# A change to a kernel

A Trainium2 kernel in raw Bass. Each change is traced through the code before it is run; then its result is given, and at the end why.

## The inputs

From the reference program:

~~~python
kernel_name = 'mk_xattn_ffn_d4_seqx_r8_b044a9'
~~~

The reference program's inputs, by name, type and shape:

~~~text
x: float32 [16, 128, 128]
ctx_512: float32 [16, 77, 64]
L0_xattn_Wq: float32 [128, 128]
L0_xattn_bq: float32 [128]
L0_xattn_Wk: float32 [64, 128]
L0_xattn_bk: float32 [128]
L0_xattn_Wv: float32 [64, 128]
L0_xattn_bv: float32 [128]
L0_xattn_Wo: float32 [128, 128]
L0_xattn_bo: float32 [128]
L0_ffn_wr: float32 [128, 8]
L0_ffn_br: float32 [8]
L0_ffn_w1: float32 [8, 128, 512]
L0_ffn_b1: float32 [8, 512]
L0_ffn_w2: float32 [8, 512, 128]
L0_ffn_b2: float32 [8, 128]
L1_xattn_Wq: float32 [128, 1024]
L1_xattn_Wk: float32 [64, 1024]
L1_xattn_Wv: float32 [64, 1024]
L1_xattn_Wo: float32 [1024, 128]
L1_xattn_bo: float32 [128]
L1_ffn_w1: float32 [128, 512]
L1_ffn_b1: float32 [512]
L1_ffn_w2: float32 [512, 128]
L1_ffn_b2: float32 [128]
L2_xattn_ln1_g: float32 [128]
L2_xattn_ln1_b: float32 [128]
L2_xattn_ln2_g: float32 [128]
L2_xattn_ln2_b: float32 [128]
L2_xattn_a1_wq: float32 [16, 128, 32]
L2_xattn_a1_wk: float32 [16, 128, 32]
L2_xattn_a1_wv: float32 [16, 128, 32]
L2_xattn_a1_li1_w: float32 [512, 128]
L2_xattn_a1_li1_b: float32 [128]
L2_xattn_a1_lnx_g: float32 [128]
L2_xattn_a1_lnx_b: float32 [128]
L2_xattn_a1_lny_g: float32 [128]
L2_xattn_a1_lny_b: float32 [128]
L2_xattn_a1_ln3_g: float32 [128]
L2_xattn_a1_ln3_b: float32 [128]
L2_xattn_a1_li2_w: float32 [128, 512]
L2_xattn_a1_li2_b: float32 [512]
L2_xattn_a1_li3_w: float32 [512, 128]
L2_xattn_a1_li3_b: float32 [128]
L2_xattn_a2_wq: float32 [16, 128, 32]
L2_xattn_a2_wk: float32 [16, 64, 32]
L2_xattn_a2_wv: float32 [16, 64, 32]
L2_xattn_a2_li1_w: float32 [512, 128]
L2_xattn_a2_li1_b: float32 [128]
L2_xattn_a2_lnx_g: float32 [128]
L2_xattn_a2_lnx_b: float32 [128]
L2_xattn_a2_lny_g: float32 [64]
L2_xattn_a2_lny_b: float32 [64]
L2_xattn_a2_ln3_g: float32 [128]
L2_xattn_a2_ln3_b: float32 [128]
L2_xattn_a2_li2_w: float32 [128, 512]
L2_xattn_a2_li2_b: float32 [512]
L2_xattn_a2_li3_w: float32 [512, 128]
L2_xattn_a2_li3_b: float32 [128]
L2_ffn_rw1: float32 [128, 128]
L2_ffn_rb1: float32 [128]
L2_ffn_rw2: float32 [128, 8]
L2_ffn_rb2: float32 [8]
L2_ffn_we1: float32 [8, 128, 512]
L2_ffn_be1: float32 [8, 512]
L2_ffn_we2: float32 [8, 512, 128]
L2_ffn_be2: float32 [8, 128]
L3_xattn_Wq: float32 [128, 128]
L3_xattn_Wkv: float32 [256, 64]
L3_xattn_Wo: float32 [128, 128]
L3_ffn_W1: float32 [8, 128, 512]
L3_ffn_W2: float32 [8, 512, 128]
L3_ffn_Wg: float32 [128, 8]
L3_ffn_bg: float32 [8]
~~~

## The kernel

This version passes the check below. Parts that the changes do not touch are left out, as marked.

~~~python
import concourse.bass as bass
import concourse.mybir as mybir
from contextlib import ExitStack
F32 = mybir.dt.float32
BF16 = mybir.dt.bfloat16
U32 = mybir.dt.uint32
ALU = mybir.AluOpType
ACT = mybir.ActivationFunctionType
AX = mybir.AxisListType
B, S, D = 16, 128, 128
CT, CD = 77, 64
CP = 80
H = 16
E, F = 8, 512
FC = F // 128
GB = 4
NG = B // GB
GT = GB * S
BANK = 512
LN_EPS = 1e-5
ROUND8 = 1.5 * 2.0 ** 15
ROUND2 = 1.5 * 2.0 ** 21
LENT_FROM = E * F
ROUND0 = 2.0 ** 23
STAGE = 640
MOE_STAGE = 512
# ... lines 27 to 31 left out
    return out, at
def weight_tables():
# ... lines 34 to 40 stand in the diff
        "L0m": [("w1", E * F), ("w2", E * F)],
        "L2m": [("w1", E * F), ("w2", E * F)],
        "L3m": [("w1", E * F), ("w2", E * F)],
# ... lines 44 to 49 left out
COLS, N_COLS = table([("L1b1", FC), ("a1b2", FC), ("a2b2", FC), ("L2rb1", 1),
                      ("a1xg", 1), ("a1xb", 1), ("a1yg", 1), ("a1yb", 1), ("a13g", 1), ("a13b", 1),
# ... lines 52 to 58 stand in the diff
def sorted_tiles(k):
    return (k * HB * S + E * (S - 1)) // S
# ... lines 61 to 64 left out
def batches_of(g):
    return list(range(GB * g, GB * g + GB))
def group(g):
    return slice(GB * g, GB * g + GB)
# ... lines 69 to 75 left out
        self.engine, self.seen = engine, {}
    def wait_ge(self, sem, value):
        if self.seen.get(sem.num, 0) < value:
            self.seen[sem.num] = value
            self.engine.wait_ge(sem, value)
class Tally:
    def __init__(self):
        self.n = 0
    def one(self):
        self.n += 1
        return 1
# ... lines 87 to 93 stand in the diff
        self.nc, self.x_in, self.ctx_in, self.weights_in = nc, x_in, ctx_in, weights_in
        self.pairs_in, self.cols_in, self.wide_in, self.x_out = pairs_in, cols_in, wide_in, x_out
        self.WT, self.bias_in = weight_tables(), bias_in
        def sb(name, shape, dt):
            return es.enter_context(nc.sbuf_tensor(name, shape, dt))
        def sem(name):
            return es.enter_context(nc.semaphore(name))
# ... lines 101 to 110 left out
        self.xn = sb("xn", [128, 2, GB, D], F32)
# ... lines 112 to 117 left out
        self.moments = sb("moments", [128, B, 2], F32)
        self.rstd, self.shift = sb("rstd", [128, B], F32), sb("shift", [128, B], F32)
# ... lines 120 to 131 left out
        self.psum = es.enter_context(nc.psum_tensor("psum", [128, 8, BANK], F32))
# ... lines 133 to 159 left out
        self.stage_done = sem("stage_done")
        self.filled, self.scored = sem("filled"), sem("scored")
# ... lines 162 to 174 stand in the diff
        self.ctx_normed = sem("ctx_normed")
# ... lines 176 to 179 left out
        self.shift_ready = sem("shift_ready")
        self.head_rows_copied, self.keys_repeated = sem("head_rows_copied"), sem("keys_repeated")
        self.keys_spread = [sem(f"keys_spread{i}") for i in range(2)]
# ... lines 183 to 189 stand in the diff
        for name in LOADS:
            step = STAGE if name in WEIGHTS_IN else MOE_STAGE
            for a in range(0, self.WT[name][1], step):
                self.chunks.append((name, a, min(step, self.WT[name][1] - a)))
# ... lines 194 to 199 left out
    def carve(self, at, n, dt=F32):
        v = self.area[:, at:at + n]
        return v if dt == F32 else v.bitcast(dt)
    def col(self, name, i=0, n=1):
        return self.cols[:, COLS[name][0] + i:COLS[name][0] + i + n]
# ... lines 205 to 209 left out
    def w(self, name, part, i=0, n=None):
        dest = self.dest[WEIGHTS_IN[name]]
        a, m = self.WT[name][0][part]
        n = m if n is None else n
        return dest[:, 0, a + i:a + i + n], dest[:, 1, a + i:a + i + n]
# ... lines 215 to 224 left out
    def emptied_at(self, key):
        t = self.turn[key]
        return self.emptied[t % 4], t // 4 + 1
    def added_after(self, R):
        return NG * (R.number + 1)
    def number_of(self, stage):
        return STAGES.index(stage)
# ... lines 232 to 242 left out
HF_AT = 8192
HL_AT = HF_AT + 2 * 2048
RT_AT = HL_AT + 2 * 1024
PW_AT = HL_AT + 2 * 1024
BASE_AT = PM_AT
assert PW_AT + 20 * 512 <= AREA and BASE_AT + 2048 <= HF_AT
class Normed:
    def __init__(self, src, dst, gain, shift, number, twice=False, also=None, stored=False):
        self.src, self.dst, self.twice, self.also, self.stored, self.number = src, dst, twice, also, stored, number
        self.gain, self.shift = (v.unsqueeze(1).broadcast_to([128, GB, D]) for v in (gain, shift))
        self.steps = 3
    def group(self, g):
        return self.dst[:, group(g), :]
class Attention:
    def __init__(self, K, name, number, hd, residual, gain=None, bias=None, keys_from_x=False, bo=None, context=None,
                 prepare=None, late=None, affine0=0):
        self.affine0 = affine0
        self.name, self.number, self.hd, self.residual, self.gain, self.bias = name, number, hd, residual, gain, bias
        self.keys_from_x, self.bo = keys_from_x, bo
        self.prepare, self.late = prepare, late
# ... lines 263 to 268 left out
        self.scale = float(hd) ** -0.5
# ... lines 270 to 308 left out
    def __init__(self, K, name, number, order, residual, bq=None, bk=None, bv=None, bo=None, late=None):
        self.name, self.number, self.order, self.residual, self.late = name, number, order, residual, late
        self.bq, self.bk, self.bv, self.bo = bq, bk, bv, bo
        self.scale = 8.0 ** -0.5
# ... lines 313 to 346 left out
class FeedForward:
    def __init__(self, K, name, wname, act_fn, source, accumulate, b1, b2, gain=None, pwl=False, add_source=False,
                 base_loaded=False, split0=0, affine0=0):
        self.split0, self.affine0 = split0, affine0
        self.name, self.wname, self.act_fn, self.source, self.accumulate = name, wname, act_fn, source, accumulate
        self.b1, self.b2, self.gain, self.pwl = b1, b2, gain, pwl
        self.add_source, self.base_loaded = add_source, base_loaded
# ... lines 354 to 361 stand in the diff
        self.name, self.number, self.tile0, self.act_fn = name, number, tile0, act_fn
        self.wr, self.br, self.router_hidden, self.k = K.wd(wr), K.wd(br), router_hidden, k
        self.b1, self.b2, self.add_normed, self.context_too = b1, b2, add_normed, context_too
        self.NT = NT = sorted_tiles(k)
        self.chunks, self.where = [], {}
        for half in range(HALVES):
# ... lines 368 to 376 left out
        self.normed = K.carve(0, B * D).rearrange("p (b d) -> p b d", b=B)
# ... lines 378 to 380 left out
        self.HF = [K.carve(HF_AT + F * i, F) for i in range(self.n_hidden)]
        self.HL = [K.carve(HL_AT + F // 2 * i, F // 2, BF16) for i in range(self.n_hidden)]
# ... lines 383 to 405 left out
        self.w1, self.w2 = ([K.moe[h][p] for h in range(2)] for p in range(2))
# ... lines 407 to 415 left out
        return sum(m for _, _, m in self.chunks[:n])
    def in_half(self, n):
        half, a, m = self.chunks[n]
        return slice(a - self.NT * half, a - self.NT * half + m)
    def context_steps(self, tile):
        if not (self.context_too and 0 <= tile - self.NT < 3 * NG):
            return None, None
        g, step = divmod(tile - self.NT, 3)
        return (g if step == 0 else None), (g if step == 2 else None)
def tensor_program(K, pe):
    sem = Waiter(pe)
    turns, fills, scored, hidden_n, contracted = Tally(), Tally(), Tally(), Tally(), Tally()
    xn, stages = Tally(), Tally()
# ... lines 429 to 435 left out
        K.turn[key] = t
# ... lines 437 to 440 left out
        K.fill[key] = fills.n
# ... lines 442 to 463 left out
    def attention(A):
# ... lines 465 to 476 left out
        def project(g, kind, tile):
# ... lines 478 to 481 left out
            if kind == "q":
                tokens_ready(g)
                terms = three(A.qw[0][:, c], A.qw[1][:, c], K.xT_hi[:, xs], K.xT_lo[:, xs])
            elif A.keys_from_x:
                tokens_ready(g, keys=True)
                terms = three(A.kw[0][:, c], A.kw[1][:, c], K.yT_hi[:, xs], K.yT_lo[:, xs])
            else:
                cg = A.ctx_t[:, group(g), 0:CT]
                terms = [(A.kw[0][:, c], cg), (A.kw[1][:, c], cg)]
            filled(products(bank[:, 0:n], terms), name, kind, g, tile)
        def values(b):
            g, j = b // GB, b % GB
            for a, n in A.value_parts():
# ... lines 495 to 497 left out
                if A.keys_from_x:
                    tokens_ready(g, keys=True)
                    yh, yl = (v[:, g % 2, S * j:S * j + S] for v in (K.yT_hi, K.yT_lo))
                    terms = [(yh, A.vw[0][:, c]), (yl, A.vw[0][:, c]), (yh, A.vw[1][:, c])]
# ... lines 502 to 509 left out
        def row_maxima(b, banks):
            g, j = b // GB, b % GB
            Q, KT = A.QTs[g % 2], A.KTs[g % 2]
# ... lines 513 to 522 left out
        def key_scores(b):
            g, j, s = b // GB, b % GB, b % 2
            Q, KT = A.QTs[g % 2], A.KTs[g % 2]
# ... lines 526 to 591 left out
        before, after = A.first_jobs()
# ... lines 593 to 619 left out
    def dense(A):
# ... lines 621 to 679 left out
        def outputs(b):
# ... lines 681 to 685 left out
            for half in range(2):
                n = 2 * b + half
                sem.wait_ge(K.exp_done, A.half0 + n + 1)
                terms = []
# ... lines 690 to 703 left out
        def out_project(b):
            bank = take(name, "out", b)
            sem.wait_ge(*K.emptied_at((name, "t", b)))
            terms = [(A.OT[:, 0], A.ow[0]), (A.OT[:, 1], A.ow[0]), (A.OT[:, 0], A.ow[1])]
# ... lines 708 to 740 left out
    def feed_forward(N):
# ... lines 742 to 746 left out
        def hidden(g):
            xs = g % 2
            for c in range(FC):
                a = 128 * c
                bank = take(name, "h", g, c)
                sem.wait_ge(K.w_split, K.w_last[N.wname])
                if N.gain is None:
                    sem.wait_ge(*K.emptied_at((name, "x", g)))
                else:
                    sem.wait_ge(K.affine_split, N.affine0 + g + 1)
                filled(products(bank, three(N.w1[0][:, a:a + 128], N.w1[1][:, a:a + 128], K.xT_hi[:, xs], K.xT_lo[:, xs])),
                       name, "h", g, c)
# ... lines 759 to 769 stand in the diff
                ins = products(bank[:, D * j:D * j + D], terms)
# ... lines 771 to 782 left out
    def routed(R):
# ... lines 784 to 788 left out
        def g_route(g):
            src, key = K.xT[:, g % 2], (name, "x", g)
            if R.router_hidden is not None:
# ... lines 792 to 794 left out
                src, key = R.RT[g % 2], (name, "rh", g)
# ... lines 796 to 819 left out
        xn.n = xn0 + NG
        def turn_chunk(n):
            _, a, m = R.chunks[n]
# ... lines 823 to 828 left out
        def load_experts(half):
            sem.wait_ge(K.experts_w, HALVES * R.number + half + 1)
            _, values = K.nc.values_load_multi_w_load_instructions(
# ... lines 832 to 847 left out
        bank_of = {}
# ... lines 849 to 864 left out
        for tile in range(HALVES * NT + 2):
# ... lines 866 to 874 left out
            _, turned = R.context_steps(tile)
# ... lines 876 to 886 left out
    attention(K.L2a2)
    feed_forward(K.L2f2)
    routed(K.L2m)
    dense(K.L3x)
    routed(K.L3m)
# ... lines 892 to 898 stand in the diff
    def end():
        act.drain().then_inc(K.stage_done, stages.one())
    def split_weights(n, lent=0):
# ... lines 902 to 905 left out
        act.activation(K.halves_of(n)[0], K.stage[:, n % 2, 0:m], ACT.Copy).then_inc(K.w_copied, w_copies.one())
    def copy_hi(out, bank, key, bias=None):
# ... lines 908 to 913 left out
    def stacked_hi(n, bank, key, ring, users):
        if len(users) >= 2:
            sem.wait_ge(*K.emptied_at(users[-2]))
        copy_hi(ring[len(users) % 2][:, 0:n], bank, key)
# ... lines 918 to 923 stand in the diff
        sem.wait_ge(K.load_small, 48)
# ... lines 925 to 930 left out
    def attention(A):
        name, hd = A.name, A.hd
        begin()
        if A.late is not None:
            sem.wait_ge(K.results_saved[1], A.late.saved)
# ... lines 936 to 997 left out
        before, after = A.first_jobs()
# ... lines 999 to 1020 left out
    def dense(A):
        name = A.name
        begin()
        if A.late is not None:
            sem.wait_ge(K.results_saved[1], A.late.saved)
# ... lines 1026 to 1031 left out
            ins.then_inc(K.head_rows_set, 1)
        def keys_hi(g):
# ... lines 1034 to 1047 stand in the diff
            copy_hi(K.xT_hi[:, g % 2], bank_of((name, "x", g)), (name, "x", g))
        def repeat_keys(g):
# ... lines 1050 to 1056 left out
        def queries_hi(g):
            if g >= 1:
                sem.wait_ge(K.queries_out, 16 * (NG * A.order + g))
# ... lines 1060 to 1081 left out
        def exponentials(b, half):
# ... lines 1083 to 1086 left out
            act.activation(A.PF[n % 4], K.psum[:, 2 * half:2 * half + 2, :].rearrange("p k n -> p (k n)")[:, 0:5 * S],
                           ACT.Exp, scale=A.scale).then_inc(K.exp_done, exps.one())
        def turn_outputs(b):
            if b >= 1:
                sem.wait_ge(K.filled, K.fill[name, "out", b - 1])
            copy_hi(A.OT[:, 0], bank_of((name, "t", b))[:, 0:128], (name, "t", b), A.bv)
# ... lines 1093 to 1099 stand in the diff
        queries_hi(0)
        values(0)
        for b in range(B + 4):
# ... lines 1103 to 1110 left out
            if 0 <= b - 1 < B:
                turn_maxima(b - 1)
# ... lines 1113 to 1119 stand in the diff
                    queries_hi(ahead)
# ... lines 1121 to 1126 left out
    def feed_forward(N):
        name = N.name
        begin()
        def group_turned(g):
            xs, key = g % 2, (name, "x", g)
            bank = bank_of(key)
            if N.gain is None:
                if g >= 2:
                    sem.wait_ge(K.filled, K.fill[name, "h", g - 2, FC - 1])
# ... lines 1136 to 1140 left out
            act.activation(K.xT[:, xs], bank, ACT.Identity, bias=N.gain[1],
                           scale=N.gain[0]).then_inc(K.emptied[K.turn[key] % 4], 1)
            sem.wait_ge(*K.emptied_at(key))
            if g >= 2:
# ... lines 1145 to 1155 stand in the diff
                    interpolands_of(g, c)
                    continue
                key = (name, "h", g, c)
                sem.wait_ge(K.filled, K.fill[key])
                if g >= 2:
# ... lines 1161 to 1167 stand in the diff
                    group_turned(g + 1)
# ... lines 1169 to 1174 stand in the diff
    def routed(R):
# ... lines 1176 to 1183 left out
        def g_route(g):
# ... lines 1185 to 1190 left out
            act.activation(R.RT[g % 2], bank_of(key), ACT.Silu,
                           bias=K.col(R.router_hidden[1])).then_inc(K.emptied[K.turn[key] % 4], 1)
# ... lines 1193 to 1204 left out
        def load_experts(half):
            sem.wait_ge(K.load_bias, 16 * FC * len(EXPERT_BIAS))
            sem.wait_ge(K.experts_b, HALVES * R.number + half + 1)
            _, values = K.nc.values_load_multi_w_load_instructions(
# ... lines 1209 to 1211 left out
        def turn_chunk(n):
            _, _, m = R.chunks[n]
# ... lines 1214 to 1217 left out
        def hidden(tile):
# ... lines 1219 to 1225 left out
            else:
                for c in range(FC):
                    cs = slice(128 * c, 128 * c + 128)
                    ins = act.activation(R.HF[u][:, cs], bank[:, cs], R.act_fn,
                                         bias=K.expert_bias[R.b1][c][:, bass.ds(at_b[tile], 1)])
# ... lines 1231 to 1240 left out
        for tile in range(HALVES * NT + 2):
# ... lines 1242 to 1248 left out
            _, turned = R.context_steps(tile)
# ... lines 1250 to 1267 left out
def vector_program(K, dve):
    sem = Waiter(dve)
    hi, xn, norms, stats, affines, stages = Tally(), Tally(), Tally(), Tally(), Tally(), Tally()
    recips, ones_set, chain, p_split, scaled = Tally(), Tally(), Tally(), Tally(), Tally()
    hidden_split, knots, rounded, base_added = Tally(), Tally(), Tally(), Tally()
# ... lines 1273 to 1278 left out
    def bank_of(key):
        return K.work[K.turn[key] % 4]
    def empty(ins, key):
        ins.then_inc(K.emptied[K.turn[key] % 4], 1)
    def chained(ins):
        ins.then_inc(K.routed, chain.one())
        sem.wait_ge(K.routed, chain.n)
    def norm_stats(src, g, parts=slice(0, 128)):
# ... lines 1287 to 1292 left out
        ins.then_inc(K.moments_ready, norms.one())
        return norms.n
    def norm_apply(src, g, out, number):
        sem.wait_ge(K.rstd_ready, number)
        for i, b in enumerate(batches_of(g)):
# ... lines 1298 to 1303 stand in the diff
        if bias is None:
            ins = dve.tensor_tensor(out, bank, high, ALU.subtract)
        else:
            ins = dve.scalar_tensor_tensor(out, bank, bias, high, ALU.add, ALU.subtract)
        empty(ins, key)
# ... lines 1309 to 1315 left out
    def start():
        for n in range(2):
            high, low = K.halves_of(n)
            sem.wait_ge(K.w_copied, n + 1)
# ... lines 1320 to 1333 left out
    def attention(A):
        name, L, hd = A.name, A.L, A.hd
        number = {}
# ... lines 1337 to 1342 left out
        N = A.prepare
# ... lines 1344 to 1366 left out
        def g_norm(g):
            if g >= 2:
                sem.wait_ge(K.filled, K.fill[name, "x", g - 2])
            norm_apply(A.residual, g, K.xn[:, g % 2], number["x", g]).then_inc(K.xn_ready, xn.one())
# ... lines 1371 to 1433 left out
        steps = N.steps if N is not None else 0
        for step in range(steps):
# ... lines 1436 to 1438 left out
        before, after = A.first_jobs()
# ... lines 1440 to 1478 left out
    def dense(A):
        name = A.name
        number = {}
        begin()
        if A.late is not None:
            sem.wait_ge(K.results_saved[1], A.late.saved)
        def g_stats(g):
# ... lines 1486 to 1495 stand in the diff
            for at, n in ((0, 64), (256, CP - 64)):
                ins = dve.tensor_copy(A.KM[:, at:at + 4 * n].rearrange("p (h k) -> p h k", h=4),
                                      K.col("own_head", 0, 4).unsqueeze(2).broadcast_to([128, 4, n]))
# ... lines 1499 to 1501 left out
        def mask_keys(g):
            if g >= 1:
                sem.wait_ge(K.keys_out, 16 * (NG * A.order + g))
            for part in range(2):
                if part == 1:
                    sem.wait_ge(*K.emptied_at((name, "k", g)))
# ... lines 1508 to 1562 left out
        def out_project(b):
            key = (name, "out", b)
            sem.wait_ge(K.filled, K.fill[key])
            empty(dve.tensor_tensor(A.residual[:, b, :], A.residual[:, b, :], bank_of(key)[:, 0:D], ALU.add), key)
        spread_masks()
# ... lines 1568 to 1574 stand in the diff
        preset_values(1)
        values(0)
        for b in range(B + 4):
# ... lines 1578 to 1589 left out
                row_maxima(b, (2, 3))
# ... lines 1591 to 1597 stand in the diff
                if b % GB == 2:
# ... lines 1599 to 1604 left out
    def feed_forward(N):
# ... lines 1606 to 1615 stand in the diff
                split_lo(K.xT_lo[:, xs], bank_of(key), K.xT_hi[:, xs], key)
            else:
                sem.wait_ge(K.hi_copied, hi.n + 1)
                hi.one()
                dve.tensor_tensor(K.xT_lo[:, xs], K.xT[:, xs], K.xT_hi[:, xs],
                                  ALU.subtract).then_inc(K.affine_split, affines.one())
            if N.add_source:
                if N.base_loaded:
                    sem.wait_ge(K.x1_back, 16)
# ... lines 1625 to 1664 stand in the diff
                                  ALU.subtract).then_inc(K.hidden_split, hidden_split.one())
        def contract(g):
            key = (name, "y", g)
            acc, bank = N.accumulate[:, group(g), :], bank_of(key)
            v = bank.rearrange("p (b d) -> p b d", b=GB)
            sem.wait_ge(K.filled, K.fill[key])
            if N.pwl:
                if g >= 1:
                    sem.wait_ge(K.routed, number["acc", g - 1])
                r = K.xT[:, 0].rearrange("p (b d) -> p b d", b=GB)
                empty(dve.tensor_scalar(r, v, ROUND8, ROUND8, ALU.add, ALU.subtract), key)
                sem.wait_ge(*K.emptied_at(key))
                dve.tensor_tensor(acc, acc, r, ALU.add).then_inc(K.routed, chain.one())
                number["acc", g] = chain.n
                return
            if N.add_source:
# ... lines 1681 to 1689 stand in the diff
                    number[g + 2] = norm_stats(N.source, g + 2)
                if N.pwl and g + 1 < NG:
                    group_turned(g + 1)
                hidden(g)
# ... lines 1694 to 1702 stand in the diff
        bs = group(g)
        sem.wait_ge(K.gathered[g], R.gathered)
        if R.k == 1:
            dve.tensor_tensor(K.x[:, bs, :], K.x[:, bs, :], R.own[g][0], ALU.add).then_inc(K.own_added, own_added.one())
            return
        for c in range(R.k):
            if c:
                sem.wait_ge(K.routed, chain.n)
# ... lines 1711 to 1713 left out
            if c < R.k - 1:
                ins.then_inc(K.routed, chain.one())
        ins.then_inc(K.own_added, own_added.one())
    def routed(R):
        name, NT, k = R.name, R.NT, R.k
        number = {}
        begin()
        def g_norm(g):
            norm_apply(K.x, g, R.normed[:, group(g)], number[g]).then_inc(K.xn_ready, xn.one())
# ... lines 1723 to 1818 left out
        def contract(tile):
            n, j = R.where[tile]
            _, a, m = R.chunks[n]
# ... lines 1822 to 1835 left out
        for tile in range(HALVES * NT + 2):
# ... lines 1837 to 1846 left out
            normed, turned = R.context_steps(tile)
# ... lines 1848 to 1861 left out
    feed_forward(K.L2f2)
    routed(K.L2m)
    dense(K.L3x)
    routed(K.L3m)
    for g in range(NG // HALVES, NG):
# ... lines 1867 to 1873 stand in the diff
        pool.drain().then_inc(K.stage_done, stages.one())
    def rstd(parts, bs):
        r = K.rstd[parts, bs]
        n = bs.stop - bs.start
        sem.wait_ge(K.moments_ready, norms.n + 1)
        norms.one()
        pool.tensor_scalar(r, K.moments[parts, bs, 1], LN_EPS, None, ALU.add).then_inc(K.var_ready, 1)
        sem.wait_ge(K.var_ready, norms.n)
        pool.tensor_tensor(r, r, K.col("half", 0, n)[parts, :], ALU.pow).then_inc(K.rstd_ready, 1)
    def split_weights(n):
        high, low = K.halves_of(n)
        sem.wait_ge(K.w_copied, n + 1)
        pool.tensor_tensor(low, K.stage[:, n % 2, 0:K.chunks[n][2]], high, ALU.subtract).then_inc(K.w_split, 1)
    def gather(R, g):
        half = g // (NG // HALVES)
# ... lines 1889 to 1898 left out
    def attention(A):
        begin()
        N = A.prepare
# ... lines 1902 to 1929 left out
        steps = N.steps if N is not None else 0
        for step in range(steps):
# ... lines 1932 to 1950 left out
    def dense(A):
# ... lines 1952 to 1964 left out
        def exponentials_lo(b, half):
            n = 2 * b + half
            sem.wait_ge(K.exp_done, A.half0 + n + 1)
            pool.tensor_tensor(A.PL[n % 4], A.PF[n % 4], A.PH[n % 4], ALU.subtract).then_inc(K.p_split, 1)
# ... lines 1969 to 1980 left out
                split_weights(n)
# ... lines 1982 to 1995 stand in the diff
            if g < NG:
# ... lines 1997 to 2009 stand in the diff
    def routed(R):
        NT = R.NT
# ... lines 2012 to 2031 left out
        for half in range(HALVES):
# ... lines 2033 to 2057 left out
def sync_program(K, sp):
    sem = Waiter(sp)
# ... lines 2060 to 2085 left out
        for step in range(2):
# ... lines 2087 to 2092 left out
        N = A.prepare
# ... lines 2094 to 2105 left out
    def dense(A):
# ... lines 2107 to 2129 left out
        sem.wait_ge(K.head_rows_set, 4 * (A.order + 1))
# ... lines 2131 to 2139 left out
    def feed_forward(N):
        if N.base_loaded:
            sem.wait_ge(K.stage_done, 4 * K.number_of(N.name))
# ... lines 2143 to 2148 stand in the diff
        NT = R.NT
        if R.context_too:
            sem.wait_ge(K.stage_done, 4 * K.number_of(R.name))
            sem.wait_ge(K.rows_zeroed, 16 * HALVES)
            for r in range(2):
                sp.dma_start(R.raw[0:CT, :, r, :], K.ctx_in.rearrange("b t c -> t b c")).then_inc(K.ctx_again, 16)
        for n, (half, a, m) in enumerate(R.chunks):
            sem.wait_ge(K.scattered[half], R.scattered)
            sp.dma_start(R.tiles[:, a:a + m, :], R.in_tiles[half][:, R.in_half(n), :]).then_inc(K.tiles_loaded[n], 16)
        for tile in range(HALVES * NT + 2):
            if tile >= 2:
                n, j = R.where[tile - 2]
                half, a, m = R.chunks[n]
                if j == m - 1:
                    sem.wait_ge(*K.emptied_at((R.name, "y", n)))
# ... lines 2164 to 2184 left out
def layers(K):
    col, wd = K.col, K.wd
    routed = []
# ... lines 2188 to 2200 left out
    K.L0x = Dense(K, "L0x", 0, 0, K.x, bq=col("L0bq"), bk=col("L0bk"), bv=col("L0bv"), bo="L0bo")
    K.L0m = expert_layer("L0m", ACT.Gelu, "L0wr", "L0br", None, 1, b1="L0b1", b2="L0b2", context_too=True)
    K.L1x = attention("L1x", 1, 64, K.x, bo="L1bo", late=K.L0m)
    K.L1f = FeedForward(K, "L1f", "L1f", None, K.x, K.x, b1="L1b1", b2="L1b2", pwl=True)
    K.L2a1 = attention("L2a1", 2, 32, K.res2, gain=(col("a1xg"), col("a1xb")), bias=(col("a1yg"), col("a1yb")),
                       keys_from_x=True, bo="a1bo",
                       prepare=Normed(K.x, K.res2, wd("ln1g"), wd("ln1b"), 0, twice=True, stored=True))
    K.L2f1 = FeedForward(K, "L2f1", "L2a1", ACT.Gelu, K.res2, K.base, b1="a1b2", b2="a1b3",
                         gain=(col("a13g"), col("a13b")), add_source=True, base_loaded=True, affine0=8)
    K.L2a2 = attention("L2a2", 3, 32, K.res2, gain=(col("a2xg"), col("a2xb")), context=K.ctx2T, bo="a2bo",
                       prepare=Normed(K.base, K.res2, wd("ln2g"), wd("ln2b"), 1, also=K.x), affine0=12)
    K.L2f2 = FeedForward(K, "L2f2", "L2a2", ACT.Gelu, K.res2, K.x, b1="a2b2", b2="a2b3",
                         gain=(col("a23g"), col("a23b")), add_source=True, split0=FC * NG, affine0=16)
    K.L2m = expert_layer("L2m", ACT.Silu, "L2rw2", "L2rb2", ("L2rw1", "L2rb1"), 2, b1="L2be1", b2="L2be2", add_normed=True)
    K.L3x = Dense(K, "L3x", 4, 1, K.x, late=K.L2m)
    K.L3m = expert_layer("L3m", ACT.Gelu_apprx_tanh, "L3wg", "L3bg", None, 1)
    K.L0m.xn0, K.L2m.xn0, K.L3m.xn0 = NG, 7 * NG + NG, 10 * NG
def trunk_program(nc, x_in, ctx_in, weights_in, pairs_in, cols_in, wide_in, bias_in, x_out):
    es = ExitStack()
    with es:
        K = Trunk(nc, es, x_in, ctx_in, weights_in, pairs_in, cols_in, wide_in, bias_in, x_out)
        layers(K)
        with nc.Block() as block:
            @block.tensor
            def _(e):
                tensor_program(K, e)
            @block.scalar
            def _(e):
                scalar_program(K, e)
            @block.vector
            def _(e):
                vector_program(K, e)
            @block.gpsimd
            def _(e):
                gpsimd_program(K, e)
            @block.sync
            def _(e):
                sync_program(K, e)
def pack(inp):
# ... lines 2240 to 2292 left out
    part = np.arange(128)
    f32 = np.float32
    col_parts = {
# ... lines 2296 to 2298 left out
        "own_head": (part[:, None] % 32 // 8 == np.arange(4)).astype(f32),
        "own_key": ((part[:, None] // 16 == np.arange(8)) & (part[:, None] % 16 < CT - 64)).astype(f32),
        "head_row": (part[:, None] - 96 == np.arange(H)).astype(f32),
# ... lines 2302 to 2308 stand in the diff
    for n in ("a1", "a2"):
        for k, src in (("x", "lnx"), ("y", "lny"), ("3", "ln3")):
            for gb in "gb":
                v = row(a(f"{X}{n}_{src}_{gb}")).transpose(1, 0)
# ... lines 2313 to 2315 left out
        return np.repeat(row(v), 128, axis=0)
# ... lines 2317 to 2327 left out
    bias = cat([by_chunk(expert_bias[k]) for k in EXPERT_BIAS])
    return weights, np.ascontiguousarray(pairs), cols, wide, bias
def kernel(**inputs):
# ... lines 2331 to 2334 left out
    weights, pairs, cols, wide, bias = pack(inputs)
# ... lines 2336 to 2347 left out
~~~

## The check

Each version is built for the chip and then run in the instruction-level simulator with its race detector on. The run must end, and the outputs must be finite and agree with the reference within bounds. A version can fail by a data race, a semaphore race, a deadlock, NaN or inf, wrong values, a read of memory that it has not written, or a refusal by the build. The simulator fills memory that was never written with NaN and refuses most reads of bytes that still belong to an earlier tile.

## Change 1, to the kernel above

~~~diff
--- before.py
+++ after.py
@@ -34,7 +34,7 @@
     t = {
         "L0x": [("q", 128), ("k", 128), ("v", 128), ("o", 128)],
         "L1x": [("q", 1024), ("k", 1024), ("v", 1024), ("o", 1024)],
-        "L1f": [("w1", 512), ("w2", 512)],
+        "L1f": [("w1", 512)],
         "L2a1": [("q", 512), ("k", 512), ("v", 512), ("o", 512), ("w1", 512), ("w2", 512)],
         "L2a2": [("q", 512), ("k", 512), ("v", 512), ("o", 512), ("w1", 512), ("w2", 512)],
         "L3x": [("q", 128), ("k", 128), ("v", 128), ("o", 128)],
@@ -52,7 +52,7 @@
                       ("a2xg", 1), ("a2xb", 1), ("a2yg", 1), ("a2yb", 1), ("a23g", 1), ("a23b", 1),
                       ("own_head", 4), ("own_key", 8), ("head_row", H), ("cmask", 1), ("L0bq", 1), ("L0bk", 1),
                       ("L0bv", 1), ("pmask", 1), ("knot", 2),
-                      ("round8", 1), ("half", B), ("iota", E)])
+                      ("half", B), ("iota", E)])
 EXPERT_BIAS = ["L0b1", "L2be1"]
 HALVES = 2
 HB = B // HALVES
@@ -87,7 +87,7 @@
 LOADS = ["L0x", "L0m", "L1x", "L1f", "L2m", "L2a1", "L2a2", "L3x", "L3m"]
 WEIGHTS_IN = {"L0x": "w_b", "L1x": "w_a", "L1f": "w_b", "L2a1": "w_a", "L2a2": "w_b", "L3x": "w_a"}
 STAGES = ["start", "L0x", "L0m", "L1x", "L1f", "L2a1", "L2f1", "L2a2", "L2f2", "L2m", "L3x", "L3m"]
-LOADED_IN = {"start": 2, "L0x": 20, "L0m": 2, "L1x": 18, "L1f": 5, "L2a1": 5, "L2f1": 0, "L2a2": 1, "L2f2": 0, "L2m": 0,
+LOADED_IN = {"start": 2, "L0x": 20, "L0m": 2, "L1x": 17, "L1f": 5, "L2a1": 5, "L2f1": 0, "L2a2": 1, "L2f2": 0, "L2m": 0,
              "L3x": 16, "L3m": 0}
 class Trunk:
     def __init__(self, nc, es, x_in, ctx_in, weights_in, pairs_in, cols_in, wide_in, bias_in, x_out):
@@ -162,13 +162,14 @@
         self.hidden_filled, self.contracted = sem("hidden_filled"), sem("contracted")
         self.emptied = [sem(f"emptied{i}") for i in range(4)]
         self.hi_copied, self.exp_done, self.activated = sem("hi_copied"), sem("exp_done"), sem("activated")
-        self.w_copied, self.interpolands, self.shifted_hidden = sem("w_copied"), sem("interpolands"), sem("shifted_hidden")
+        self.w_copied, self.interpolands = sem("w_copied"), sem("interpolands")
         self.gate_exp, self.pair_copied, self.gained = sem("gate_exp"), sem("pair_copied"), sem("gained")
         self.small_ready, self.xn_ready, self.moments_ready = sem("small_ready"), sem("xn_ready"), sem("moments_ready")
         self.stats_done, self.affine_split = sem("stats_done"), sem("affine_split")
         self.recip_done, self.ones_set, self.scaled = sem("recip_done"), sem("ones_set"), sem("scaled")
         self.hidden_split, self.knots, self.rounded = sem("hidden_split"), sem("knots"), sem("rounded")
-        self.pwl_chain, self.base_added, self.routed = sem("pwl_chain"), sem("base_added"), sem("routed")
+        self.above_knot, self.stepped, self.interpolated = sem("above_knot"), sem("stepped"), sem("interpolated")
+        self.base_added, self.routed, self.second_loaded = sem("base_added"), sem("routed"), sem("second_loaded")
         self.chosen_set, self.indexed = sem("chosen_set"), sem("indexed")
         self.experts_w, self.experts_b = sem("experts_w"), sem("experts_b")
         self.tile_split, self.own_added, self.gate_diff = sem("tile_split"), sem("own_added"), sem("gate_diff")
@@ -183,7 +184,7 @@
         self.queries_spread = [sem(f"queries_spread{i}") for i in range(2)]
         self.var_ready, self.rstd_ready, self.p_split = sem("var_ready"), sem("rstd_ready"), sem("p_split")
         self.p_masked, self.w_split, self.shifted = sem("p_masked"), sem("w_split"), sem("shifted")
-        self.steps_ready, self.pwl_split, self.ones_ready = sem("steps_ready"), sem("pwl_split"), sem("ones_ready")
+        self.steps_ready = sem("steps_ready")
         self.zero_set, self.sort_ready, self.every_set = sem("zero_set"), sem("sort_ready"), sem("every_set")
         self.turn, self.fill = {}, {}
         at, self.chunks, self.w_last = 0, [], {}
@@ -354,8 +355,13 @@
         self.HF = [K.carve(HF_AT + 2048 * i, 2048).rearrange("p (c n) -> p c n", c=FC) for i in range(2)]
         self.HH = [upper(K.carve(HF_AT + 2048 * i, 2048)).rearrange("p (c n) -> p c n", c=FC) for i in range(2)]
         self.HL = [K.carve(HL_AT + 1024 * i, 1024, BF16).rearrange("p (c n) -> p c n", c=FC) for i in range(2)]
-        self.PW = [[K.carve(PW_AT + 512 * (5 * s + i), 512) for i in range(5)] for s in range(4)]
-        self.w1, self.w2 = K.w(wname, "w1"), K.w(wname, "w2")
+        self.PW = [[K.carve(PW_AT + 512 * (4 * s + i), 512) for i in range(4)] for s in range(4)]
+        self.above = [K.psum[:, s, :] for s in range(2)]
+        self.w1 = K.w(wname, "w1")
+        if pwl:
+            self.w2_f32 = K.carve(HL_AT, 512)
+        else:
+            self.w2 = K.w(wname, "w2")
 class Routed:
     def __init__(self, K, name, number, tile0, act_fn, wr, br, router_hidden, k, b1=None, b2=None, add_normed=False,
                  context_too=False):
@@ -759,11 +765,18 @@
         def contract(g):
             u = g % 2
             bank = take(name, "y", g)
-            sem.wait_ge(K.pwl_split if N.pwl else K.hidden_split, N.split0 + FC * (g + 1))
+            if N.pwl:
+                sem.wait_ge(K.second_loaded, 16)
+                sem.wait_ge(K.rounded, FC * (g + 1))
+            else:
+                sem.wait_ge(K.hidden_split, N.split0 + FC * (g + 1))
             for j in range(GB):
                 terms = []
                 for c in range(FC):
                     a = 128 * c
+                    if N.pwl:
+                        terms.append((N.HF[u][:, c, S * j:S * j + S], N.w2_f32[:, a:a + 128]))
+                        continue
                     h_hi, h_lo = N.HH[u][:, c, S * j:S * j + S], N.HL[u][:, c, S * j:S * j + S]
                     terms += [(h_hi, N.w2[0][:, a:a + 128]), (h_lo, N.w2[0][:, a:a + 128]), (h_hi, N.w2[1][:, a:a + 128])]
                 terms.append((K.ones[:, 0:128], K.pr(N.b2)))
@@ -892,7 +905,7 @@
 def scalar_program(K, act):
     sem = Waiter(act)
     hi, w_copies, exps, activated, stages = Tally(), Tally(), Tally(), Tally(), Tally()
-    gained, shifted_hidden, interpolands, gate_exps = Tally(), Tally(), Tally(), Tally()
+    gained, interpolands, gate_exps, shifts = Tally(), Tally(), Tally(), Tally()
     in_tmp = []
     def begin():
         sem.wait_ge(K.stage_done, 4 * stages.n)
@@ -918,6 +931,15 @@
         users.append(key)
     def bank_of(key):
         return K.work[K.turn[key] % 4]
+    def normed(name, src, g):
+        if g >= 2:
+            sem.wait_ge(K.filled, K.fill[name, "x", g - 2])
+        sem.wait_ge(K.shift_ready, shifts.n + 1)
+        shifts.one()
+        for i, b in enumerate(batches_of(g)):
+            ins = act.activation(K.xn[:, g % 2, i, :], src[:, b, :], ACT.Identity, bias=K.shift[:, b:b + 1],
+                                 scale=K.rstd[:, b:b + 1])
+        ins.then_inc(K.xn_ready, 1)
     def start():
         for n in range(2):
             split_weights(n)
@@ -1034,14 +1056,6 @@
             if g >= 1:
                 sem.wait_ge(K.keys_masked, NG * A.order + g)
             copy_hi(A.KC[:, 0], bank_of((name, "k", g))[:, 0:GB * CP], (name, "k", g), A.bk)
-        def g_norm(g):
-            if g >= 2:
-                sem.wait_ge(K.filled, K.fill[name, "x", g - 2])
-            sem.wait_ge(K.shift_ready, NG * A.order + g + 1)
-            for i, b in enumerate(batches_of(g)):
-                ins = act.activation(K.xn[:, g % 2, i, :], A.residual[:, b, :], ACT.Identity, bias=K.shift[:, b:b + 1],
-                                     scale=K.rstd[:, b:b + 1])
-            ins.then_inc(K.xn_ready, 1)
         def group_turned(g):
             if g >= 2:
                 sem.wait_ge(K.filled, K.fill[name, "q", g - 2])
@@ -1093,7 +1107,7 @@
         keys_hi(0)
         repeat_keys(0)
         head_rows(0)
-        g_norm(0)
+        normed(name, A.residual, 0)
         for t in range(1, 4):
             head_rows(t)
         group_turned(0)
@@ -1113,7 +1127,7 @@
             if ahead < NG:
                 if b % GB == 0:
                     keys_hi(ahead)
-                    g_norm(ahead)
+                    normed(name, A.residual, ahead)
                 if b % GB == 1:
                     group_turned(ahead)
                 if b % GB == 2:
@@ -1145,11 +1159,13 @@
                 sem.wait_ge(K.filled, K.fill[name, "h", g - 2, FC - 1])
             act.activation(K.xT_hi[:, xs], K.xT[:, xs], ACT.Copy).then_inc(K.hi_copied, hi.one())
         def interpolands_of(g, c):
-            r1, knot, y0, y1, _ = N.PW[(FC * g + c) % 4]
-            sem.wait_ge(K.knots, FC * g + c + 1)
+            n = FC * g + c
+            _, knot, y0, y1 = N.PW[n % 4]
+            sem.wait_ge(K.knots, n + 1)
+            if n >= 4:
+                sem.wait_ge(K.interpolated, n - 3)
             act.activation(y0, knot, ACT.Gelu, bias=K.col("knot", 0))
             act.activation(y1, knot, ACT.Gelu, bias=K.col("knot", 1)).then_inc(K.interpolands, interpolands.one())
-            act.activation(r1, r1, ACT.Identity, bias=K.col("round8")).then_inc(K.shifted_hidden, shifted_hidden.one())
         def hidden(g):
             for c in range(FC):
                 if N.pwl:
@@ -1161,7 +1177,9 @@
                     sem.wait_ge(K.filled, K.fill[name, "y", g - 2])
                 act.activation(N.HF[g % 2][:, c, :], bank_of(key), N.act_fn,
                                bias=K.col(N.b1, c)).then_inc(K.emptied[K.turn[key] % 4], 1)
+        normed(name, N.source, 0)
         group_turned(0)
+        normed(name, N.source, 1)
         for g in range(NG + 1):
             if g < NG:
                 if N.pwl and g + 1 < NG:
@@ -1169,6 +1187,8 @@
                 hidden(g)
                 if not N.pwl and g + 1 < NG:
                     group_turned(g + 1)
+                if g + 2 < NG:
+                    normed(name, N.source, g + 2)
             for n in K.loads_of(name, g):
                 split_weights(n)
         end()
@@ -1298,6 +1318,10 @@
             ins = dve.tensor_scalar(out[:, i, :], src[:, b, :], K.moments[:, b, 0:1], K.rstd[:, b:b + 1],
                                     ALU.subtract, ALU.mult)
         return ins
+    def shift_of(g, number):
+        sem.wait_ge(K.rstd_ready, number)
+        dve.scalar_tensor_tensor(K.shift[:, group(g)], K.moments[:, group(g), 0], -1.0, K.rstd[:, group(g)], ALU.mult,
+                                 ALU.mult).then_inc(K.shift_ready, 1)
     def split_lo(out, bank, high, key, bias=None):
         sem.wait_ge(K.hi_copied, hi.n + 1)
         hi.one()
@@ -1486,10 +1510,6 @@
             if A.late is not None and g >= NG // HALVES:
                 sem.wait_ge(K.own_added, K.added_after(A.late) - NG + g + 1)
             number[g] = norm_stats(A.residual, g)
-        def g_shift(g):
-            sem.wait_ge(K.rstd_ready, number[g])
-            dve.scalar_tensor_tensor(K.shift[:, group(g)], K.moments[:, group(g), 0], -1.0, K.rstd[:, group(g)], ALU.mult,
-                                     ALU.mult).then_inc(K.shift_ready, 1)
         def group_turned(g):
             split_lo(K.xT_lo[:, g % 2], bank_of((name, "x", g)), K.xT_hi[:, g % 2], (name, "x", g))
         def spread_masks():
@@ -1568,7 +1588,7 @@
         g_stats(0)
         keys_lo(0)
         mask_keys(0)
-        g_shift(0)
+        shift_of(0, number[0])
         group_turned(0)
         queries_lo(0)
         preset_values(0)
@@ -1591,7 +1611,7 @@
             if ahead < NG:
                 if b % GB == 0:
                     keys_lo(ahead)
-                    g_shift(ahead)
+                    shift_of(ahead, number[ahead])
                 if b % GB == 1:
                     mask_keys(ahead)
                     group_turned(ahead)
@@ -1606,10 +1626,6 @@
         name = N.name
         number, unfinished = {}, []
         begin()
-        def g_norm(g):
-            if g >= 2:
-                sem.wait_ge(K.filled, K.fill[name, "x", g - 2])
-            norm_apply(N.source, g, K.xn[:, g % 2], number[g]).then_inc(K.xn_ready, xn.one())
         def group_turned(g):
             xs, key = g % 2, (name, "x", g)
             if N.gain is None:
@@ -1625,40 +1641,50 @@
                 acc = N.accumulate[:, group(g), :]
                 dve.tensor_tensor(acc, acc, N.source[:, group(g), :], ALU.add).then_inc(K.base_added, base_added.one())
                 number["added", g] = base_added.n
+        def rounded_hidden(g, c):
+            n, key = FC * g + c, (name, "h", g, c)
+            sem.wait_ge(K.filled, K.fill[key])
+            empty(dve.tensor_scalar(N.PW[n % 4][0], bank_of(key), K.col(N.b1, c), ROUND8, ALU.add, ALU.add), key)
         def knots_of(g, c):
-            n, key = FC * g + c, (name, "h", g, c)
-            r1, knot, _, _, _ = N.PW[n % 4]
-            sem.wait_ge(K.filled, K.fill[key])
-            if n >= 4:
-                sem.wait_ge(K.pwl_split, n - 3)
-            empty(dve.tensor_scalar(r1, bank_of(key), K.col(N.b1, c), ROUND8, ALU.add, ALU.add), key)
-            sem.wait_ge(*K.emptied_at(key))
+            n = FC * g + c
+            r1, knot, _, _ = N.PW[n % 4]
+            sem.wait_ge(*K.emptied_at((name, "h", g, c)))
             dve.tensor_scalar(knot, r1, ROUND8 + 0.125, ROUND2, ALU.subtract, ALU.add).then_inc(K.knots, knots.one())
-            unfinished.append((g, c))
+            sem.wait_ge(K.knots, knots.n)
+            dve.scalar_tensor_tensor(N.above[n % 2], knot, ROUND8 - ROUND2, r1, ALU.add, ALU.subtract).then_inc(K.above_knot, 1)
         def interpolate(g, c):
             n = FC * g + c
-            r1, knot, y0, y1, part = N.PW[n % 4]
+            _, _, y0, step = N.PW[n % 4]
+            above = N.above[n % 2]
             y = N.HF[g % 2][:, c, :]
-            sem.wait_ge(K.shifted_hidden, n + 1)
-            dve.scalar_tensor_tensor(part, knot, -ROUND2, r1, ALU.add, ALU.subtract).then_inc(K.pwl_chain, 1)
             sem.wait_ge(K.steps_ready, n + 1)
-            sem.wait_ge(K.pwl_chain, 3 * n + 1)
-            dve.scalar_tensor_tensor(part, part, -4.0, y1, ALU.mult, ALU.mult).then_inc(K.pwl_chain, 1)
+            sem.wait_ge(K.above_knot, n + 1)
+            dve.scalar_tensor_tensor(above, above, -4.0, step, ALU.mult, ALU.mult).then_inc(K.stepped, 1)
             if g >= 2:
                 sem.wait_ge(K.filled, K.fill[name, "y", g - 2])
-            sem.wait_ge(K.pwl_chain, 3 * n + 2)
-            dve.tensor_tensor(y, part, y0, ALU.add).then_inc(K.pwl_chain, 1)
-            sem.wait_ge(K.pwl_chain, 3 * n + 3)
+            sem.wait_ge(K.stepped, n + 1)
+            dve.tensor_tensor(y, above, y0, ALU.add).then_inc(K.interpolated, 1)
+        def round_result(g, c):
+            y = N.HF[g % 2][:, c, :]
+            sem.wait_ge(K.interpolated, FC * g + c + 1)
             dve.tensor_scalar(y, y, ROUND8, ROUND8, ALU.add, ALU.subtract).then_inc(K.rounded, rounded.one())
-        def finish(leave, up_to=NG):
-            while len(unfinished) > leave and unfinished[0][0] <= up_to:
-                interpolate(*unfinished.pop(0))
+        def finish(up_to):
+            while unfinished and unfinished[0][0] <= up_to:
+                tile = unfinished.pop(0)
+                interpolate(*tile)
+                round_result(*tile)
         def hidden(g):
             u = g % 2
             for c in range(FC):
                 if N.pwl:
+                    rounded_hidden(g, c)
+                    late = unfinished.pop(0) if len(unfinished) == 2 else None
+                    if late is not None:
+                        interpolate(*late)
                     knots_of(g, c)
-                    finish(2)
+                    if late is not None:
+                        round_result(*late)
+                    unfinished.append((g, c))
                     continue
                 sem.wait_ge(*K.emptied_at((name, "h", g, c)))
                 dve.tensor_tensor(N.HL[u][:, c, :], N.HF[u][:, c, :], N.HH[u][:, c, :],
@@ -1681,9 +1707,9 @@
                 sem.wait_ge(K.base_added, number["added", g])
             empty(dve.tensor_tensor(acc, acc, v, ALU.add), key)
         number[0], number[1] = norm_stats(N.source, 0), norm_stats(N.source, 1)
-        g_norm(0)
+        shift_of(0, number[0])
+        shift_of(1, number[1])
         group_turned(0)
-        g_norm(1)
         for g in range(NG + 1):
             if g < NG:
                 if g + 2 < NG:
@@ -1694,9 +1720,9 @@
                 if not N.pwl and g + 1 < NG:
                     group_turned(g + 1)
                 if g + 2 < NG:
-                    g_norm(g + 2)
+                    shift_of(g + 2, number[g + 2])
             if g >= 1:
-                finish(0, up_to=g - 1)
+                finish(g - 1)
                 contract(g - 1)
         end()
     def add_own(R, g):
@@ -1867,7 +1893,7 @@
         add_own(K.L3m, g)
 def gpsimd_program(K, pool):
     sem = Waiter(pool)
-    norms, stages, masks, shifted, steps, pwl_split = Tally(), Tally(), Tally(), Tally(), Tally(), Tally()
+    norms, stages, masks, shifted, steps = Tally(), Tally(), Tally(), Tally(), Tally()
     def begin():
         sem.wait_ge(K.stage_done, 4 * stages.n)
     def end():
@@ -1982,14 +2008,6 @@
         end()
     def feed_forward(N):
         begin()
-        unfinished = []
-        def finish(leave, up_to=NG):
-            while len(unfinished) > leave and unfinished[0][0] <= up_to:
-                g, c = unfinished.pop(0)
-                u, n = g % 2, FC * g + c
-                sem.wait_ge(K.rounded, n + 1)
-                pool.tensor_tensor(N.HL[u][:, c, :], N.HF[u][:, c, :], N.HH[u][:, c, :],
-                                   ALU.subtract).then_inc(K.pwl_split, pwl_split.one())
         rstd(slice(0, 128), group(0))
         rstd(slice(0, 128), group(1))
         for g in range(NG + 1):
@@ -1997,13 +2015,10 @@
                 if g + 2 < NG:
                     rstd(slice(0, 128), group(g + 2))
                 for c in range(FC if N.pwl else 0):
-                    _, _, y0, y1, _ = N.PW[(FC * g + c) % 4]
-                    sem.wait_ge(K.interpolands, FC * g + c + 1)
-                    pool.tensor_tensor(y1, y1, y0, ALU.subtract).then_inc(K.steps_ready, steps.one())
-                    unfinished.append((g, c))
-                    finish(2)
-            if g >= 1:
-                finish(0, up_to=g - 1)
+                    n = FC * g + c
+                    _, _, y0, step = N.PW[n % 4]
+                    sem.wait_ge(K.interpolands, n + 1)
+                    pool.tensor_tensor(step, step, y0, ALU.subtract).then_inc(K.steps_ready, steps.one())
             for n in K.loads_of(N.name, g):
                 split_weights(n)
         end()
@@ -2143,6 +2158,9 @@
             for g in range(NG):
                 sem.wait_ge(K.x1_saved[g], 16)
             sp.dma_start(K.base.rearrange("p b d -> p (b d)"), K.x1_dram).then_inc(K.x1_back, 16)
+        if N.pwl:
+            sem.wait_ge(K.stage_done, 4 * K.number_of(N.name))
+            sp.dma_start(N.w2_f32, K.weights_in[N.wname][:, F:2 * F]).then_inc(K.second_loaded, 16)
         for g in range(NG + 1):
             prefetch(N.name, g)
     def routed(R):
@@ -2302,7 +2320,6 @@
         "cmask": row(-(part // 64).astype(f32)).transpose(1, 0),
         "pmask": row(-(part % 2).astype(f32)).transpose(1, 0),
         "knot": np.tile(np.array([[-ROUND2, 0.25 - ROUND2]], f32), (128, 1)),
-        "round8": np.full((128, 1), -ROUND8, f32),
         "half": np.full((128, B), -0.5, f32),
         "iota": np.tile(np.arange(E).astype(f32), (128, 1)),
     }
~~~

### Trace

1. Hunks in order.
 - `weight_tables`: "L1f" keeps only `("w1", 512)`. `COLS`: "round8" goes.
 - `LOADED_IN`: L1x goes from 18 to 17.
 - Semaphores: `shifted_hidden`, `pwl_chain`, `pwl_split` and `ones_ready` go; `above_knot`, `stepped`, `interpolated` and `second_loaded` come.
 - `FeedForward`: `PW` has 4 sets of 4 buffers; `above` is PSUM banks 0 and 1; `w2_f32` is carved at `HL_AT` for pwl.
 - PE `contract`: pwl multiplies fp32 `HF` by `w2_f32`, after `second_loaded` and `rounded`.
 - ACT: a shared `normed` serves dense and feed-forward; `interpolands_of` loses the r1 shift and gains a wait on `interpolated`.
 - DVE: a shared `shift_of`; the pwl chain is reordered, with `above` in PSUM.
 - Pool: the pwl lo split goes. SP: a DMA fills `w2_f32`. `pack`: "round8" goes.

2. Chunk counts. With steps of 640 and 512 the chunks are L0x 1, L0m 16, L1x 7, L1f 1 (was 2: 640+384), L2m 16, L2a1 5, L2a2 5, L3x 1, L3m 16, total 68. `LOADED_IN` sums 2+20+2+17+5+5+0+1+0+0+16+0 = 68. Cumulative counts are 41 after L1x (chunk 40 ends L2m), 46 after L1f (L2a1 is 41 to 45) and 51 after L2a1 (L2a2 is 46 to 50). Each destination is therefore filled in the same stage as before, and w_b is not refilled until L1f has ended.

3. Does `w2_f32` overlap a live buffer? `HL_AT` = 8192+4096 = 12288, so it covers 12288 to 12799. `HF` ends at 12288 and `PW_AT` = 14336. `HL` overlaps it, but Pool's writes to `HL` are removed for pwl and `hidden` on DVE takes `continue` before the `HL` write. `PW` now takes 16·512, under the asserted 20·512.

4. Is the DMA ordered? SP waits `stage_done` ≥ 4·4 = 16, the same value the engines' `begin` uses, so the engines' L1x work has drained. The source `[:, F:2 * F]` is columns 512 to 1023, where the old table put w2. The array's own shape is built in lines left out, which the diff does not alter. PE reads only after `sem.wait_ge(K.second_loaded, 16)`, the full count that the Trainium skill's DMA page requires before data counts as landed. The blocked SP queue delays only L1f prefetches, which stages up to L1x cannot need: by the counts above L1x loads chunks 24 to 40 under its own name.

5. PE operands. `HF` slices are [128,128] fp32 and the weights [128,128] fp32, one dtype per matmul; the ones-by-bias term is a separate matmul into the same fp32 bank. Index `a = 128 * c` matches the w2 layout. Full fp32 replaces the three-term split, so precision does not fall.

6. Are banks 0 and 1 free in L1f? Feed-forward PE outputs all come from `take`, read back as `K.work[...]`. Dense scores sit at `K.psum[:, 2 * half:2 * half + 2, :]`, that is banks 0 to 3, live beside `bank_of` banks in the same stage. The definition of `work` is left out, but four buffers apart from banks 0 to 3 of eight are banks 4 to 7. Only DVE touches `above` during L1f.

7. Legality of the PSUM ops. The Trainium skill's PSUM page allows VectorE fp32 writes and at most one PSUM tensor input. `above` is written from two SBUF inputs; the second op reads `above` and SBUF `step`; the third reads `above` and SBUF `y0`. One PSUM input each.

8. Arithmetic. r1 = x + ROUND8; knot = r1 − ROUND8 − 0.125 + ROUND2, equal to ROUND2 + k/4. Then `knot + (ROUND8 - ROUND2)` = 49152 + k/4; the immediate is −3096576, exact in fp32, and the ulp at 49152 is 2^-8, so the sum is exact. Subtracting r1 gives k/4 − x, which is what the old `part` held. ACT still reads knot with the "knot" bias.

9. DVE tile loop. Tiles 0 and 1 run `rounded_hidden` and `knots_of` and append, with no `interpolate` or `round_result`. Tile 2: `rounded_hidden(2)`, `interpolate(0)`, `knots_of(2)`, `round_result(0)`. A middle tile 6 treats 4 in the same way. At g = 4, `finish(3)` does 14 and 15. `contract(g-1)` comes after `hidden(g)`, when tiles through 4g+1 are rounded, so PE's `rounded` ≥ 4g can be met; the last value is 16.

10. Does `knots_of(n)` overwrite `above[n % 2]` while `interpolate(n-2)` still reads it? The old read, `dve.tensor_tensor(y, above, y0, ...)`, has no direct wait before the new write. Between them stands the knot op, with `sem.wait_ge(K.knots, knots.n)` before the write. VectorE is strict FIFO and that knot op came after the read, so its completion covers the read.

11. Reuse of the `PW` slots four tiles on.
 - r1 of n−4 was last read by the `above_knot` op, awaited in `interpolate(n-4)` at tile n−2.
 - knot of n−4 is read by ACT; `interpolate(n-4)` waited `steps_ready`, which follows Pool's wait on `interpolands`.
 - y0 and step are rewritten by ACT after `interpolated` ≥ n−3, meaning tile n−4's add is done; its step read was awaited by `stepped` ≥ n−3 before that add, and Pool's access by `steps_ready`.
 The removed `pwl_split` wait is thereby replaced for every buffer.

12. `HF` reuse: `interpolate` for g ≥ 2 still waits for the fill of y of g−2. `round_result` waits `interpolated` ≥ n+1, so the in-place rounding sees the finished add.

13. Could the pwl chain deadlock? ACT tile n needs knots n+1 and interpolated n−3. When DVE has issued `knots_of(n)` it has finished `interpolate(n-2)`, so the second is already met. `interpolate(n-2)` needs Pool's step n−2, which needs ACT tile n−2 and only knots n−1. No cycle.

14. The normalisation move. DVE issues `shift_of(0)`, `shift_of(1)`, then `group_turned(0)`; ACT runs `normed(0)`, `group_turned(0)`, `normed(1)`. In trip g ACT runs `normed(g+2)` after `hidden(g)`, and DVE issues `shift_of(g+2)` at the matching point, after `norm_stats(g+2)`. `shifts.n` runs over the stages: L0x 1 to 4, L1f 5 to 8, L2f1 9 to 12, L2f2 13 to 16, L3x 17 to 20, where the old formula restarted L3x at 5. The count fits the added increments.

15. `xn` and x. `normed(g)` waits `K.fill[name, "x", g - 2]` before rewriting half g % 2; `xn_ready` still gets one increment per group. In L1f source and accumulator are both K.x: DVE's `contract(g)` waits the y fill, which follows PE's use of xn(g) and hence ACT's read of x(g). `shift` columns differ per group, and stages are separated by the drains.

16. Removed names: no printed line after the change uses them; left-out lines cannot be checked.

17. Weighing: no fault was found on any schedule. The riskiest new access is the reuse of `above[n % 2]` in PSUM, closed by `sem.wait_ge(K.knots, knots.n)` after an in-order knot op; next is the `w2_f32` load, closed by `second_loaded`. The forecast is that the version passes.

Verdict before the run: it passes the check (chance of passing: 87 in 100).

### Result

The version passed the check. It also gave the right result on a Trainium2 chip.

## Why change 1 passed

A near version was refused by the build:

~~~text
ValueError: I-28587 (InstTensorTensor): ins[1], tensor 'psum', is in PSUM, which the Pool engine (nc.gpsimd) cannot read or write, and the compiler refuses it. Issue this instruction on nc.vector or nc.scalar, or give it a tensor in SBUF
  line 2250, in trunk_program: @block.gpsimd
  line 2252, in _: gpsimd_program(K, e)
  line 2062, in gpsimd_program: feed_forward(K.L1f)
  line 2020, in feed_forward: pool.tensor_tensor(step, step, N.lower[n % 4], ALU.subtract).then_inc(K.steps_ready, steps.one())
~~~

From that version to this one (the hunks that bear on the fault; one other is left out):

~~~diff
--- before.py
+++ after.py
@@ -357,5 +357,5 @@
         self.HL = [K.carve(HL_AT + 1024 * i, 1024, BF16).rearrange("p (c n) -> p c n", c=FC) for i in range(2)]
         self.PW = [[K.carve(PW_AT + 512 * (4 * s + i), 512) for i in range(4)] for s in range(4)]
-        self.lower = [K.psum[:, s, :] for s in range(4)]
+        self.above = [K.psum[:, s, :] for s in range(2)]
         self.w1 = K.w(wname, "w1")
         if pwl:
@@ -1161,9 +1161,9 @@
         def interpolands_of(g, c):
             n = FC * g + c
-            _, knot, _, y1 = N.PW[n % 4]
+            _, knot, y0, y1 = N.PW[n % 4]
             sem.wait_ge(K.knots, n + 1)
             if n >= 4:
                 sem.wait_ge(K.interpolated, n - 3)
-            act.activation(N.lower[n % 4], knot, ACT.Gelu, bias=K.col("knot", 0))
+            act.activation(y0, knot, ACT.Gelu, bias=K.col("knot", 0))
             act.activation(y1, knot, ACT.Gelu, bias=K.col("knot", 1)).then_inc(K.interpolands, interpolands.one())
         def hidden(g):
@@ -1648,20 +1648,21 @@
         def knots_of(g, c):
             n = FC * g + c
-            r1, knot, below, _ = N.PW[n % 4]
+            r1, knot, _, _ = N.PW[n % 4]
             sem.wait_ge(*K.emptied_at((name, "h", g, c)))
             dve.tensor_scalar(knot, r1, ROUND8 + 0.125, ROUND2, ALU.subtract, ALU.add).then_inc(K.knots, knots.one())
             sem.wait_ge(K.knots, knots.n)
-            dve.scalar_tensor_tensor(below, knot, ROUND8 - ROUND2, r1, ALU.add, ALU.subtract).then_inc(K.below_knot, 1)
+            dve.scalar_tensor_tensor(N.above[n % 2], knot, ROUND8 - ROUND2, r1, ALU.add, ALU.subtract).then_inc(K.above_knot, 1)
         def interpolate(g, c):
             n = FC * g + c
-            _, _, below, step = N.PW[n % 4]
+            _, _, y0, step = N.PW[n % 4]
+            above = N.above[n % 2]
             y = N.HF[g % 2][:, c, :]
             sem.wait_ge(K.steps_ready, n + 1)
-            sem.wait_ge(K.below_knot, n + 1)
-            dve.scalar_tensor_tensor(below, below, -4.0, step, ALU.mult, ALU.mult).then_inc(K.stepped, 1)
+            sem.wait_ge(K.above_knot, n + 1)
+            dve.scalar_tensor_tensor(above, above, -4.0, step, ALU.mult, ALU.mult).then_inc(K.stepped, 1)
             if g >= 2:
                 sem.wait_ge(K.filled, K.fill[name, "y", g - 2])
             sem.wait_ge(K.stepped, n + 1)
-            dve.tensor_tensor(y, below, N.lower[n % 4], ALU.add).then_inc(K.interpolated, 1)
+            dve.tensor_tensor(y, above, y0, ALU.add).then_inc(K.interpolated, 1)
         def round_result(g, c):
             y = N.HF[g % 2][:, c, :]
@@ -2016,7 +2017,7 @@
                 for c in range(FC if N.pwl else 0):
                     n = FC * g + c
-                    step = N.PW[n % 4][3]
+                    _, _, y0, step = N.PW[n % 4]
                     sem.wait_ge(K.interpolands, n + 1)
-                    pool.tensor_tensor(step, step, N.lower[n % 4], ALU.subtract).then_inc(K.steps_ready, steps.one())
+                    pool.tensor_tensor(step, step, y0, ALU.subtract).then_inc(K.steps_ready, steps.one())
             for n in K.loads_of(N.name, g):
                 split_weights(n)
~~~

The rule is that the Pool engine cannot read or write PSUM. The Trainium skill's PSUM page states it, and the build message states it too.

The interpolation is shared by ACT, Pool and DVE, and this version puts one of its buffers in PSUM. The split keeps that legal. `above` is written and read by DVE alone, in two PSUM banks. The lower Gelu value, which Pool must subtract, stays in SBUF: `act.activation(y0, knot, ACT.Gelu, bias=K.col("knot", 0))`, with `y0` from `K.carve`. Pool then runs `pool.tensor_tensor(step, step, y0, ALU.subtract)` on SBUF operands only.

The near version made the opposite choice: `self.lower = [K.psum[:, s, :] for s in range(4)]` held the lower value, and Pool ran `pool.tensor_tensor(step, step, N.lower[n % 4], ALU.subtract)`. The message names that instruction, its `ins[1]` and `psum`, so the cause is pinned. Whether anything else in the near version would have failed is not run.

On DVE, each of the three operations on `above` has at most one PSUM input, as the PSUM page requires. Its reuse two tiles later follows an in-order knot operation and `sem.wait_ge(K.knots, knots.n)`.

The trace in hindsight. The forecast was right. Step 7 came nearest to the deciding rule, checking PSUM operands for DVE, but it never states that Pool's `step` and `y0` must be in SBUF, which is where the near version broke. Steps 10 and 11 carry the reuse of `above` and `PW`. The counts recompute: 68 chunks, `stage_done` 16, immediate −3096576, `rounded` 16. Step 6 rests on the left-out definition of `work`, step 4 partly on the left-out prefetch and array shape, and step 16 leaves unseen uses open. The pass in the check settles those three for this build; the chip run gave the right result.

To carry over. When a change moves a buffer of a multi-engine chain between SBUF and PSUM, list every engine that reads or writes it: a Pool instruction with a PSUM operand is refused, and a VectorE instruction may take at most one tensor input from PSUM.
